# A change to a kernel

A Trainium2 kernel in Tile. Each change is traced through the code before it is run; then its result is given, and at the end why.

## The inputs

From the reference program:

~~~python
kernel_name = 'mk_adaln_ffn_d1_seqx_r4_f74301'
_drawn_inputs = setup_inputs
def setup_inputs(seed: int=0):
    np.random.seed(seed)
    _w = jnp.asarray
    def _rec_inputs():
        import jax
        import jax.numpy as jnp
        _rk = jax.random.key(seed)
        x = -1.394e-06 + 0.9999 * jax.random.normal(jax.random.fold_in(_rk, 1), (16, 256, 512), jnp.float32)
        _lenS = 256 - jax.random.randint(jax.random.fold_in(_rk, 7), (16,), 0, max(1, 256 // 4) + 1, jnp.int32)
        _lenS2 = 256 - jax.random.randint(jax.random.fold_in(_rk, 8), (16,), 0, max(1, 256 // 4) + 1, jnp.int32)
        cond_2048 = -0.00499425 + 1.0058 * jax.random.normal(jax.random.fold_in(_rk, 11), (16, 512), jnp.float32)
        return (x, cond_2048)
    x, cond_2048 = _rec_inputs()
    def _L0_cond_setup():
        import jax, jax.numpy as jnp
        import numpy as np
        B, T, D = (16, 128, 512)
        key = jax.random.key(seed)
        k0, k1, k2, k3 = jax.random.split(key, 4)
        scale = 1.0 / np.sqrt(D)
        return {'initial_state': jax.random.normal(k0, (B, D), jnp.float32), 'inputs': jax.random.normal(k1, (B, T, D), jnp.float32), 'W_ih': jax.random.normal(k2, (D, 3 * D), jnp.float32) * scale, 'W_hh': jax.random.normal(k3, (D, 3 * D), jnp.float32) * scale, 'b_ih': jnp.zeros((3 * D,), jnp.float32), 'b_hh': jnp.zeros((3 * D,), jnp.float32)}
    _L0_cond_all = _L0_cond_setup()
    _L0_cond_in = {k: v for k, v in _L0_cond_all.items() if k in ('W_ih', 'W_hh', 'b_ih', 'b_hh')}
    del _L0_cond_all
    def _L0_ffn_setup():
        import jax, jax.numpy as jnp
        import numpy as np
        IN_F, OUT_F = (512, 512)
        N_EXPERTS, RANK, TOP_K = (8, 128, 2)
        key = jax.random.key(seed)
        k_x, k_r, k_a, k_b = jax.random.split(key, 4)
        hidden_states = jax.random.normal(k_x, (4, 1024, IN_F), dtype=jnp.float32)
        router_w = jax.random.normal(k_r, (IN_F, N_EXPERTS), dtype=jnp.float32) * IN_F ** (-0.5)
        Wa = jax.random.normal(k_a, (N_EXPERTS, IN_F, RANK), dtype=jnp.float32) * IN_F ** (-0.5)
        Wb = jax.random.normal(k_b, (N_EXPERTS, RANK, OUT_F), dtype=jnp.float32) * RANK ** (-0.5)
        return {'hidden_states': hidden_states, 'router_w': router_w, 'Wa': Wa, 'Wb': Wb}
    _L0_ffn_all = _L0_ffn_setup()
    _L0_ffn_in = {k: v for k, v in _L0_ffn_all.items() if k in ('router_w', 'Wa', 'Wb')}
    del _L0_ffn_all
    return {'x': x, 'cond_2048': cond_2048, 'L0_cond_W_ih': _L0_cond_in['W_ih'], 'L0_cond_W_hh': _L0_cond_in['W_hh'], 'L0_cond_b_ih': _L0_cond_in['b_ih'], 'L0_cond_b_hh': _L0_cond_in['b_hh'], 'L0_ffn_router_w': _L0_ffn_in['router_w'], 'L0_ffn_Wa': _L0_ffn_in['Wa'], 'L0_ffn_Wb': _L0_ffn_in['Wb']}
def setup_inputs(seed=0):
    import zlib
    import numpy as np
    out = dict(_drawn_inputs(seed))
    spreads = {'L0_cond_b_ih': (0.0, 0.1), 'L0_cond_b_hh': (0.0, 0.1)}
    factors = {}
    for name, (base, spread) in spreads.items():
        noise = np.random.default_rng([zlib.crc32(name.encode()), seed]).standard_normal(out[name].shape)
        drawn = base * np.exp(spread * noise) if base else spread * noise
        out[name] = jnp.asarray(drawn.astype(out[name].dtype))
    for name, factor in factors.items():
        out[name] = (out[name] * factor).astype(out[name].dtype)
    return out
~~~

## The kernel

This version passes the check below. Parts that the changes do not touch are left out, as marked.

~~~python
from contextlib import ExitStack
import concourse.bass as bass
import concourse.tile as tile
from concourse import mybir
from concourse.masks import make_identity, make_upper_triangular
from concourse._compat import with_exitstack
FP = mybir.dt.float32
I32 = mybir.dt.int32
ORDER = mybir.DependencyInfo(
    mybir.DependencyClass.NoSync, mybir.DependencyReason.DATA
)
SYNC = mybir.DependencyInfo(
    mybir.DependencyClass.Sync, mybir.DependencyReason.DATA
)
AF = mybir.ActivationFunctionType
ALU = mybir.AluOpType
AX = mybir.AxisListType
PSUM = bass.MemoryType.PSUM
P = 128
TS = 8
CHUNKS = [7, 11, 7, 4]
LAG = 10
EARLY = list(range(82, 128, 4))
ROOM = {
    "ps": 3, "xg": 4, "wg": 4, "xt": 2, "at": 2, "yg": 2, "xr": 3, "a": 1, "aT": 1,
    "hc": 1, "load": 2, "copy": 1, "turn": 2, "early": 2,
}
def keep_order(tc):
    last = {}
    for ins in list(tc.nc.cur_bb.bb.instructions):
        if ins.engine in last:
            tc.add_manual_dep(ins, last[ins.engine], ORDER, reason="order")
        last[ins.engine] = ins.name
# ... lines 34 to 47 left out
):
    nc = tc.nc
    pe, dve, act, pool, sp = nc.tensor, nc.vector, nc.scalar, nc.gpsimd, nc.sync
    B, T, D = x.shape
    E, _, R = wa.shape
    NJ = D // P
    NQ = P // 32
    NB = T // TS
    NM = TS // 2
    G = 3 * D
    HE = E // 2
    const = ctx.enter_context(tc.tile_pool(name="const", bufs=1))
    xp = ctx.enter_context(tc.tile_pool(name="xp", bufs=2))
    xtp = ctx.enter_context(tc.tile_pool(name="xtp", bufs=3))
    stp = ctx.enter_context(tc.tile_pool(name="stp", bufs=3))
    rwp = ctx.enter_context(tc.tile_pool(name="rwp", bufs=2))
    chk = ctx.enter_context(tc.tile_pool(name="chk", bufs=2))
    slb = ctx.enter_context(tc.tile_pool(name="slb", bufs=4))
    dram = ctx.enter_context(
        tc.tile_pool(name="dram", bufs=2, space=bass.MemoryType.DRAM)
    )
    dramc = ctx.enter_context(
        tc.tile_pool(name="dramc", bufs=1, space=bass.MemoryType.DRAM)
    )
    moe = ctx.enter_context(tc.tile_pool(name="moe", bufs=2))
    ps_g = ctx.enter_context(tc.tile_pool(name="ps_g", bufs=1, space=PSUM))
    ps_b = ctx.enter_context(tc.tile_pool(name="ps_b", bufs=3, space=PSUM))
    ps_r = ctx.enter_context(tc.tile_pool(name="ps_r", bufs=1, space=PSUM))
    def big(name):
        return ps_b.tile([P, 512], FP, tag="big", name=name)
    xs = {}
    def load_x(i):
        xt = xp.tile([P, NM, P], FP, tag="x", name=f"x_{i}")
        for j in range(NJ):
            for s in range(2):
                p0 = 32 * j + 16 * s
                sp.dma_start(
                    xt[p0 : p0 + B],
                    x[:, i * TS + s : (i + 1) * TS : 2, j * P : (j + 1) * P],
                )
        xs[i] = xt
    load_x(0)
    h0 = const.tile([P, P], FP, name="h0")
    dve.memset(h0, 0.0)
    for j in range(NJ):
        act.dma_start(
            h0[32 * j + 16 : 32 * j + 32, :], cond[:, j * P : (j + 1) * P]
        )
    b_rows = {}
    for side, src in enumerate((b_ih, b_hh)):
        for g in (0, 2, 1):
            tag = ("xg", "wbg")[side]
            b_rows[side, g] = slb.tile([1, D], FP, tag=tag, name=f"b_{side}_{g}")
            act.dma_start(b_rows[side, g], src[None, g * D : (g + 1) * D])
    def load_w(name, src):
        w = const.tile([P, NQ, G], FP, name=name)
        for q in range(NQ):
            for j in range(NJ):
                d0 = j * P + q * 32
                sp.dma_start(w[32 * j : 32 * j + 32, q, :], src[d0 : d0 + 32, :])
        return w
    wih = load_w("wih", w_ih)
    whh = load_w("whh", w_hh)
    load_x(1)
    wr_sb = const.tile([P, NQ, E], FP, name="wr_sb")
    wa_sb = const.tile([P, NQ, E, R], FP, name="wa_sb")
    for j in range(NJ):
        sp.dma_start(
            wr_sb[32 * j : 32 * j + 32, :, :],
            router_w[j * P : (j + 1) * P, :].rearrange("(q c) e -> c q e", c=32),
        )
        for q in range(NQ):
# ... lines 120 to 124 left out
    wb_sb = const.tile([P, E, D], FP, name="wb_sb")
    sp.dma_start(wb_sb, wb.rearrange("e r f -> r e f"))
    zero = const.tile([P, 512], FP, name="zero")
    pool.memset(zero, 0.0)
    ones = const.tile([P, 1], FP, name="ones")
    pool.memset(ones, 1.0)
    half = const.tile([P, 1], FP, name="half")
    pool.memset(half, 0.5)
    ident = const.tile([P, P], FP, name="ident")
    make_identity(nc, ident)
    upper = const.tile([P, P], FP, name="upper")
    make_upper_triangular(nc, upper, val=1.0, diag=False)
    ones_sq = const.tile([P, P], FP, name="ones_sq")
    pool.memset(ones_sq, 1.0)
    KM = max(CHUNKS)
    SM = max((2 * P * k + (P - 1) * E) // P for k in CHUNKS)
    pages = const.tile([P, KM], FP, name="pages")
    for k in range(KM):
        pool.memset(pages[:, k : k + 1], float(P * k))
    count = const.tile([P, SM], FP, name="count")
    for k in range(SM):
        pool.memset(count[:, k : k + 1], float(k))
    before = const.tile([P, E, E], FP, name="before")
    pool.memset(before, 0.0)
    for e in range(1, E):
        pool.memset(before[:, e, 0:e], 1.0)
    x_slots = [
        dramc.tile([SM * P, D], FP, name=f"x_slots_{n}") for n in range(2)
# ... lines 153 to 157 left out
    def clear(n, k):
        ins = sp.dma_start(x_slots[n][k * P : (k + 1) * P, :], zero).ins
        x_users[n].append(ins.name)
    hists = []
    for n in range(3):
        hist = const.tile([P, TS, NQ, 48], FP, name=f"hist_{n}")
        pool.memset(hist, 0.0)
        hists.append(hist)
    rt = ps_r.tile([P, 512], FP, name="rt")
    pe.matmul(rt, lhsT=zero[:, 0:P], rhs=zero, start=True, stop=True)
    banks = []
    for n in range(2):
        pair = []
        for what in ("rn", "z"):
            g = ps_g.tile([P, 512], FP, name=f"{what}_{n}")
            for j in range(NJ):
                pe.matmul(
                    g[32 * j : 32 * j + 32, :], lhsT=zero[:, 0:32], rhs=zero,
                    start=True, stop=True,
                )
            pair.append(g)
        banks.append(pair)
    bias = const.tile([P, 4, P], FP, name="bias")
    bias_ps = big("bias_ps")
    for n, parts in enumerate((((0, 0), (1, 0)), ((1, 2),), ((0, 2),), ((0, 1), (1, 1)))):
        for k, (side, g) in enumerate(parts):
            for j in range(NJ):
                pe.matmul(
                    bias_ps[32 * j : 32 * j + 32, n * P : (n + 1) * P],
                    lhsT=ones_sq[0:1, 0:32],
                    rhs=b_rows[side, g][:, j * P : (j + 1) * P],
                    start=(k == 0), stop=(k == len(parts) - 1),
                )
    act.copy(bias.rearrange("p g d -> p (g d)"), bias_ps)
    xts = {}
    early = {}
    seeds = []
    def seed(m):
        if m < T // 2:
            src = early.pop(m) if m in EARLY else bias
            for n, b in enumerate((src[:, 0:3, :], src[:, 3:4, :])):
                b = b.rearrange("p g d -> p (g d)")
                ins = act.copy(banks[m % 2][n][:, 0 : b.shape[1]], b).ins
                if seeds:
                    tc.add_manual_dep(ins, seeds[-1].name, SYNC, reason="seen")
                seeds.append(ins)
    def trans_x(m):
        if m < T // 2 and m not in EARLY:
            xt = xtp.tile([P, NQ, 32], FP, tag="xT", name=f"xT_{m}")
            dve.transpose(
                xt.rearrange("p q c -> p (q c)"), xs[m // NM][:, m % NM, :]
            )
            xts[m] = xt
    def gate_in(m, q, seen=None):
        if m in EARLY:
            return
        w = wih[:, q, :].rearrange("p (g j d) -> p g j d", g=3, j=NJ)
        rn, zb = banks[m % 2]
        for j in range(NJ):
            pe.matmul(
                rn[32 * j : 32 * j + 32, 0 : 3 * P].rearrange(
                    "p (g d) -> p g d", g=3
                )[:, 0:3:2, :],
                lhsT=xts[m][:, q, :], rhs=w[:, 0:3:2, j, :],
                start=False, stop=(q == NQ - 1), skip_group_check=True,
            )
        for j in range(NJ):
            ins = pe.matmul(
                zb[32 * j : 32 * j + 32, 0:P],
                lhsT=xts[m][:, q, :], rhs=w[:, 1, j, :],
                start=False, stop=(q == NQ - 1), skip_group_check=True,
            ).ins
            if seen is not None and j == 0:
                tc.add_manual_dep(ins, seen.name, SYNC, reason="seen")
    def softmax(i, lg, nrm):
        rn = moe.tile([P, 1], FP, tag="rn", name=f"rn_{i}")
        dve.tensor_scalar_max(rn, nrm, 2e-12)
        dve.reciprocal(rn, rn)
        ls = moe.tile([P, E], FP, tag="ls", name=f"ls_{i}")
        dve.tensor_scalar_mul(ls, lg[:, 0:E], rn)
        mx = moe.tile([P, 1], FP, tag="mx", name=f"mx_{i}")
        dve.reduce_max(mx, ls, axis=AX.X)
        dve.tensor_scalar_mul(mx, mx, -1.0)
        ex = moe.tile([P, E], FP, tag="ex", name=f"ex_{i}")
        sm = moe.tile([P, 1], FP, tag="sm", name=f"sm_{i}")
        act.activation(ex, ls, AF.Exp, bias=mx, accum_out=sm)
        return ex, sm
    def top2(i, ex, sm, mask, cb):
        pr = moe.tile([P, 14], FP, tag="pr", name=f"pr_{i}")
        pool.memset(pr[:, E:14], 2.0)
        rs = moe.tile([P, 1], FP, tag="rs", name=f"rs_{i}")
        dve.reciprocal(rs, sm)
        dve.tensor_scalar_mul(pr[:, 0:E], ex, rs)
        m8 = moe.tile([P, 8], FP, tag="m8", name=f"m8_{i}")
        dve.max(m8, pr)
        rp = moe.tile([P, 14], FP, tag="rp", name=f"rp_{i}")
        dve.match_replace(rp, m8, pr, -1.0)
        s2 = moe.tile([P, 1], FP, tag="s2", name=f"s2_{i}")
# ... lines 256 to 259 left out
    class Piece:
        def __init__(self, gap=1, cost=0.0, pe=(), then=(), takes="", gives=""):
            self.gap, self.cost = gap, cost
            self.pe, self.then = list(pe), list(then)
            self.takes, self.gives = takes.split(), gives.split()
    def tokens(h, q, c):
        b0 = 16 + 4 * c
        return h[:, :, q, b0 : b0 + 4].rearrange("p t b -> p b t")
    def router(h):
        for q in range(NQ):
            for c in range(NJ):
                pe.matmul(
                    rt[32 * c : 32 * c + E, 0:32].rearrange("p (b t) -> p b t", t=TS),
                    lhsT=wr_sb[:, q, :], rhs=tokens(h, q, c),
                    start=(q == 0), stop=(q == NQ - 1),
                )
    class Early:
        def __init__(self, m):
            self.m = m
        def load(self):
            m = self.m
            self.x = slb.tile([P, D], FP, tag="yg1", bufs=2, name=f"xe_{m}")
            for j in range(NJ):
                for s in range(2):
                    p0 = 32 * j + 16 * s
                    sp.dma_start(
                        self.x[p0 : p0 + B, 0:P],
                        x[:, 2 * m + s, j * P : (j + 1) * P],
                    )
        def turn(self):
            self.xt = slb.tile([P, NQ, 32], FP, tag="at", bufs=2, name=f"xTe_{self.m}")
            dve.transpose(self.xt.rearrange("p q c -> p (q c)"), self.x[:, 0:P])
        def into(self, what, q):
            if what == "rn" and q == 0:
                self.ps = big(f"gi_{self.m}").rearrange("p (g d) -> p g d", g=4)
            w = wih[:, q, :].rearrange("p (g j d) -> p g j d", g=3, j=NJ)
            for j in range(NJ):
                g = self.ps[32 * j : 32 * j + 32]
                if what == "rn":
                    pe.matmul(
                        g[:, 0:3:2, :], lhsT=self.xt[:, q, :], rhs=w[:, 0:3:2, j, :],
                        start=(q == 0), stop=(q == NQ - 1),
                    )
                else:
                    pe.matmul(
                        g[:, 3, :], lhsT=self.xt[:, q, :], rhs=w[:, 1, j, :],
                        start=(q == 0), stop=(q == NQ - 1),
                    )
        def keep(self):
            gi = slb.tile([P, 4, P], FP, tag="yg0", bufs=2, name=f"ge_{self.m}")
            act.copy(gi[:, 0, :], self.ps[:, 0, :])
            act.copy(gi[:, 2:4, :], self.ps[:, 2:4, :])
            pool.tensor_copy(gi[:, 1, :], bias[:, 1, :])
            pool.tensor_add(gi[:, 0, :], gi[:, 0, :], bias[:, 0, :])
            pool.tensor_add(gi[:, 2:4, :], gi[:, 2:4, :], bias[:, 2:4, :])
            self.gi = gi
        def store(self):
            self.dram = dramc.tile([P, 4, P], FP, name=f"gd_{self.m}")
            sp.dma_start(self.dram, self.gi)
            at_step(2 * self.m - 16, self.back)
        def back(self):
            early[self.m] = moe.tile([P, 4, P], FP, tag="gl", name=f"gl_{self.m}")
            sp.dma_start(early[self.m], self.dram)
        def plan(self):
            pieces = [
                Piece(then=[("load",)], takes="early"),
                Piece(gap=2, then=[("turn",)], takes="at"),
            ] + [
                Piece(gap=0, cost=c, pe=[("into", what, q)])
                for what, c in (("rn", 0.43), ("z", 0.22))
                for q in range(NQ)
            ] + [Piece(then=[("store",)], gives="early")]
            pieces[2].gap, pieces[2].takes = 1, ["ps"]
            pieces[9].then, pieces[9].gives = [("keep",)], ["ps", "at"]
            return pieces
    class Chunk:
        def __init__(self, c, k):
            self.c, self.k = c, k
            self.n_slabs = (2 * P * k + (P - 1) * E) // P
            self.mask = chk.tile([P, KM + 1, E], FP, tag="mask", name=f"mask_{c}")
            self.pre = chk.tile([P, KM + 1, E], FP, tag="pre", name=f"pre_{c}")
            self.cb = chk.tile([P, KM, E], FP, tag="cb", name=f"cb_{c}")
            pool.memset(self.pre[:, 0, :], 0.0)
            pool.memset(self.mask[:, k, :], 0.0)
            self.x = x_slots[c % 2]
            self.y = dramc.tile([self.n_slabs * P, D], FP, name=f"y_slots_{c}")
            self.rows = []
            self.scatters, self.loads = [], []
        def ranks(self):
# ... lines 349 to 351 left out
            pe.matmul(
                ps[:, 0 : n + E], lhsT=ones_sq,
                rhs=self.pre[:, 0 : k + 1, :].rearrange("p k e -> p (k e)"),
                start=True, stop=False,
            )
            pe.matmul(
                ps[:, 0 : n + E], lhsT=upper,
                rhs=self.mask[:, 0 : k + 1, :].rearrange("p k e -> p (k e)"),
                start=False, stop=True,
            )
            self.rank = chk.tile([P, KM + 1, E], FP, tag="rank", name=f"rk_{c}")
# ... lines 363 to 366 left out
        def places(self):
            c, k, S = self.c, self.k, self.n_slabs
            full = chk.tile([P, E, KM], FP, tag="full", name=f"full_{c}")
            dve.tensor_tensor(
                full[:, :, 0:k],
                self.rank[:, k, :, None].broadcast_to([P, E, k]),
                pages[:, None, 0:k].broadcast_to([P, E, k]),
                ALU.is_gt,
            )
            t8 = chk.tile([P, E], FP, tag="t8", name=f"t8_{c}")
            dve.reduce_sum(t8, full[:, :, 0:k], axis=AX.X)
            self.t8 = t8
        def places2(self):
            c, k, t8 = self.c, self.k, self.t8
            tri = chk.tile([P, E, E], FP, tag="tri", name=f"tri_{c}")
# ... lines 382 to 384 left out
            first = chk.tile([P, E], FP, tag="first", name=f"first_{c}")
            dve.reduce_sum(first, tri, axis=AX.X)
            slot = chk.tile([P, KM, E], FP, tag="slot", name=f"slot_{c}")
# ... lines 388 to 396 left out
        def places3(self):
            c, k, sv = self.c, self.k, self.sv
            self.hi = chk.tile([P, KM], FP, tag="hi", name=f"hi_{c}")
            dve.reduce_max(self.hi[:, 0:k], sv, axis=AX.X)
            lo = chk.tile([P, KM], FP, tag="lo", name=f"lo_{c}")
# ... lines 402 to 404 left out
            for v, what in ((self.hi, "ihi"), (lo, "ilo")):
                ix = chk.tile([P, KM], I32, tag=what, bufs=3, name=f"{what}_{c}")
# ... lines 407 to 410 left out
        def experts(self):
            c, k, S = self.c, self.k, self.n_slabs
            end = chk.tile([P, E], FP, tag="end", name=f"end_{c}")
            dve.tensor_add(end, self.first, self.t8)
            past = chk.tile([P, SM, E - 1], FP, tag="past", name=f"past_{c}")
# ... lines 416 to 421 left out
            ef = chk.tile([P, SM], FP, tag="ef", name=f"ef_{c}")
            dve.reduce_sum(ef[:, 0:S], past[:, 0:S, :], axis=AX.X)
            self.expert = chk.tile([P, SM], I32, tag="expert", name=f"expert_{c}")
            dve.tensor_copy(self.expert[:, 0:S], ef[:, 0:S])
        def weights(self):
            c, k = self.c, self.k
            eq = chk.tile([P, KM, E], FP, tag="eq", name=f"eq_{c}")
# ... lines 429 to 433 left out
            whi = chk.tile([P, KM], FP, tag="whi", bufs=3, name=f"whi_{c}")
            dve.reduce_sum(whi[:, 0:k], eq[:, 0:k, :], axis=AX.X)
            wlo = chk.tile([P, KM], FP, tag="wlo", bufs=3, name=f"wlo_{c}")
# ... lines 437 to 439 left out
        def fetch(self, k):
            ht = moe.tile([P, D], FP, tag="ht2", bufs=2, name=f"ht2_{self.c}_{k}")
            sp.dma_start(ht, self.rows[k].rearrange("b t d -> (b t) d"))
            self.ht = getattr(self, "ht", {})
            self.ht[k] = ht
        def scatter(self, k):
            for ix in self.idx:
                ins = pool.indirect_dma_start(
                    out=self.x[:, :],
                    out_offset=bass.IndirectOffsetOnAxis(ap=ix[:, k : k + 1], axis=0),
# ... lines 450 to 458 left out
                for name in x_users[self.c % 2]:
                    tc.add_manual_dep(ins, name, SYNC, reason="slots")
                self.scatters.append(ins.name)
        def plan(self):
            k = self.k
            pieces = [
                Piece(gap=7, cost=0.9, pe=[("ranks",)],
                      then=[("places",), ("places2",)]),
                Piece(then=[("places3",)]),
                Piece(then=[("experts",)]),
                Piece(then=[("weights",)]),
            ] + [Piece() for _ in range(k - 2)]
            pieces[0].then[:0] = [("fetch", m) for m in range(2)]
            for m in range(k):
                pieces[2 + m].then.append(("scatter", m))
                if m + 2 < k:
                    pieces[2 + m].then.append(("fetch", m + 2))
            return pieces
    class Route:
        def __init__(self, i, hist, rows, chunk, k):
            self.i, self.hist, self.rows = i, hist, rows
            self.chunk, self.k = chunk, k
        def keep(self):
            hd = dram.tile([B, TS, D], FP, tag="H", bufs=14, name=f"H_{self.i}")
            for j in range(NJ):
                for s in range(2):
                    p0 = 32 * j + 16 * s
                    sp.dma_start(
                        hd[:, s:TS:2, j * P : (j + 1) * P],
                        self.rows[p0 : p0 + B, s:TS:2, :],
                    )
            self.chunk.rows.append(hd)
        def fetch(self):
            self.ht = moe.tile([P, D], FP, tag="ht", name=f"ht_{self.i}")
            sp.dma_start(
                self.ht, self.chunk.rows[self.k].rearrange("b t d -> (b t) d")
            )
        def logits(self):
            router(self.hist)
        def soft0(self):
            self.lg = moe.tile([P, 32], FP, tag="lgs", name=f"lg_{self.i}")
            dve.transpose(self.lg, rt[:, 0:32])
        def norm(self):
            i = self.i
            ss = moe.tile([P, 1], FP, tag="ss", name=f"ss_{i}")
            act.activation(self.ht, self.ht, AF.Square, accum_out=ss)
            self.nrm = moe.tile([P, 1], FP, tag="nrm", name=f"nrm_{i}")
            pool.tensor_tensor(self.nrm, ss, half, ALU.pow)
        def soft1(self):
            self.ex, self.sm = softmax(self.i, self.lg, self.nrm)
        def soft2(self):
            ch, k = self.chunk, self.k
            top2(self.i, self.ex, self.sm, ch.mask[:, k, :], ch.cb[:, k, :])
            pool.tensor_add(ch.pre[:, k + 1, :], ch.pre[:, k, :], ch.mask[:, k, :])
        def plan(self):
            return [
                Piece(then=[("keep",)]),
                Piece(cost=0.35, pe=[("logits",)], then=[("fetch",), ("soft0",)]),
                Piece(gap=2, then=[("norm",)]),
                Piece(then=[("soft1",)]),
                Piece(then=[("soft2",)]),
            ]
    class Slab:
        def __init__(self, chunk, n):
            self.chunk, self.n = chunk, n
            self.name = f"{chunk.c}_{n}"
        def load(self):
            n, ch = self.n, self.chunk
            self.xg = slb.tile([P, P // 32, P], FP, tag="xg", name=f"xg_{self.name}")
            for j in range(NJ):
                ins = sp.dma_start(
                    self.xg[32 * j : 32 * j + 32],
                    ch.x[n * P : (n + 1) * P, j * P : (j + 1) * P].rearrange(
                        "(g s) d -> s g d", s=32
                    ),
                ).ins
                for name in ch.scatters:
                    tc.add_manual_dep(ins, name, SYNC, reason="slots")
                ch.loads.append(ins.name)
            if n == ch.n_slabs - 1:
                x_users[ch.c % 2] = ch.loads
        def weights(self):
# ... lines 541 to 544 left out
            self.wa = slb.tile([P, NQ, R], FP, tag="wag", name=f"wag_{self.name}")
            self.wb = slb.tile([P, D], FP, tag="wbg", name=f"wbg_{self.name}")
# ... lines 547 to 553 left out
        def turn(self):
            self.xt = slb.tile([P, NQ, P], FP, tag="xgT", bufs=2, name=f"xgT_{self.name}")
            dve.transpose(
                self.xt.rearrange("p q (g s) -> p g q s", s=32),
                self.xg.rearrange("p g (q c) -> p g q c", c=32),
            )
        def down(self, n):
            if n == 0:
                self.ps = big(f"at_ps_{self.name}")
            for q in (2 * n, 2 * n + 1):
                for c in range(NJ):
                    c32 = slice(32 * c, 32 * c + 32)
                    pe.matmul(
                        self.ps[c32, 0:P], lhsT=self.wa[:, q, c32],
                        rhs=self.xt[:, q, :], start=(q == 0), stop=(q == NQ - 1),
                    )
        def mid(self):
            self.at = slb.tile([P, P], FP, tag="at", bufs=2, name=f"at_{self.name}")
            act.copy(self.at, self.ps[:, 0:P])
        def up(self, n):
            if n == 0:
                self.ps = big(f"y_ps_{self.name}")
            half = slice(n * (D // 2), (n + 1) * (D // 2))
            for c in range(NJ):
                c32 = slice(32 * c, 32 * c + 32)
                pe.matmul(
                    self.ps[c32, half], lhsT=self.at[:, c32], rhs=self.wb[:, half],
                    start=True, stop=True,
                )
        def store(self):
            n = self.n
            y = slb.tile([P, D], FP, tag="y", bufs=2, name=f"y_{self.name}")
            act.copy(y, self.ps)
            sp.dma_start(self.chunk.y[n * P : (n + 1) * P, :], y)
        def plan(self):
            return [
                Piece(then=[("load",)], takes="xg load", gives="load"),
                Piece(gap=2, then=[("weights",)], takes="wg copy", gives="copy"),
                Piece(gap=2, then=[("turn",)], takes="xt turn", gives="xg turn"),
                Piece(cost=0.43, pe=[("down", 0)], takes="ps"),
                Piece(gap=0, cost=0.43, pe=[("down", 1)], then=[("mid",)],
                      takes="at", gives="ps xt"),
                Piece(cost=0.43, pe=[("up", 0)], takes="ps"),
                Piece(gap=0, cost=0.43, pe=[("up", 1)], then=[("store",)],
                      gives="ps wg at"),
            ]
    class Combine:
        def __init__(self, i, chunk, k):
            self.i, self.chunk, self.k = i, chunk, k
        def load(self):
            i, ch = self.i, self.chunk
            self.xr = moe.tile([P, D], FP, tag="xr", bufs=3, name=f"xr_{i}")
            sp.dma_start(self.xr, x[:, i * TS : (i + 1) * TS, :])
            self.y = []
            for n, ix in enumerate(ch.idx):
                y = slb.tile([P, D], FP, tag=f"yg{n}", bufs=2, name=f"yg_{i}_{n}")
                pool.indirect_dma_start(
                    out=y[:, :],
                    out_offset=None,
                    in_=ch.y[:, :],
                    in_offset=bass.IndirectOffsetOnAxis(
                        ap=ix[:, self.k : self.k + 1], axis=0
                    ),
                    bounds_check=ch.n_slabs * P - 1,
                    oob_is_err=False,
                )
                self.y.append(y)
        def add(self, n):
            i, k, o = self.i, self.k, self.xr
            dve.scalar_tensor_tensor(
                o, self.y[n], self.chunk.w[n][:, k : k + 1], o, ALU.mult, ALU.add
            )
            if n:
                sp.dma_start(out[:, i * TS : (i + 1) * TS, :], o)
        def plan(self):
            return [
                Piece(then=[("load",)], takes="xr yg"),
                Piece(gap=3, then=[("add", 0)], takes="turn", gives="turn"),
                Piece(then=[("add", 1)], takes="turn", gives="turn xr yg"),
            ]
    class Moe:
        def __init__(self, i, hist):
            self.i, self.hist = i, hist
            self.ps = {}
        def prep(self):
            i = self.i
            self.hc = moe.tile([P, NQ, P], FP, tag="hc", bufs=1, name=f"hc_{i}")
            for q in range(NQ):
                pool.tensor_copy(
                    self.hc[:, q, :].rearrange("p (b t) -> p b t", t=TS),
                    self.hist[:, :, q, 16:32].rearrange("p t b -> p b t"),
                )
            self.sq = moe.tile([P, NQ, P], FP, tag="a", bufs=1, name=f"sq_{i}")
            pool.tensor_mul(self.sq, self.hc, self.hc)
        def load(self):
            i = self.i
            self.xr = moe.tile([P, D], FP, tag="xr", bufs=3, name=f"xr_{i}")
            sp.dma_start(self.xr, x[:, i * TS : (i + 1) * TS, :])
        def route(self):
            router(self.hist)
            for q in range(NQ):
                for c in range(NJ):
                    pe.matmul(
                        rt[32 * c : 32 * c + 1, 32:64],
                        lhsT=ones, rhs=self.sq[:, q, 32 * c : 32 * c + 32],
                        start=(q == 0), stop=(q == NQ - 1),
                    )
        def soft1(self):
            i = self.i
            self.lg = moe.tile([P, 2, 32], FP, tag="lg", name=f"lg_{i}")
            dve.transpose(self.lg.rearrange("p n e -> p (n e)"), rt[:, 0:64])
            self.nrm = moe.tile([P, 1], FP, tag="nrm", name=f"nrm_{i}")
            pool.tensor_tensor(self.nrm, self.lg[:, 1, 0:1], half, ALU.pow)
        def soft2(self):
            self.ex, self.sm = softmax(self.i, self.lg[:, 0, :], self.nrm)
        def soft3(self):
            i = self.i
            mask = moe.tile([P, E], FP, tag="mask", name=f"mask_b{i}")
            self.cb = moe.tile([P, E], FP, tag="cb", name=f"cb_b{i}")
            top2(i, self.ex, self.sm, mask, self.cb)
            self.a = moe.tile([P, E, R], FP, tag="a", bufs=1, name=f"a_{i}")
            self.aT = moe.tile([P, E, P], FP, tag="aT", bufs=1, name=f"aT_{i}")
        def down(self, s, q):
            if q == 0:
                self.ps["a", s] = big(f"a_ps_{self.i}_{s}")
            for c in range(NJ):
                c32 = slice(32 * c, 32 * c + 32)
                pe.matmul(
# ... lines 682 to 689 left out
        def scale(self, s):
            e4 = slice(s * HE, (s + 1) * HE)
            dve.tensor_mul(
                self.a[:, e4, :],
                self.ps.pop(("a", s)).rearrange("p (e r) -> p e r", e=HE),
                self.cb[:, e4, None].broadcast_to([P, HE, R]),
            )
        def trans(self, s):
            ps = big(f"aT_ps_{self.i}_{s}")
            for k in range(HE):
                pe.transpose(
                    ps[:, k * P : (k + 1) * P], self.a[:, s * HE + k, :], ident
                )
            self.ps["t", s] = ps
        def evict(self, s):
            act.copy(
                self.aT[:, s * HE : (s + 1) * HE, :].rearrange("p e t -> p (e t)"),
                self.ps.pop(("t", s)),
            )
        def up(self, e):
            if e == 0:
                self.ps["o"] = big(f"o_ps_{self.i}")
            for c in range(NJ):
                c32 = slice(32 * c, 32 * c + 32)
                pe.matmul(
                    self.ps["o"][c32, :],
                    lhsT=self.aT[:, e, c32],
                    rhs=wb_sb[:, e, :],
                    start=(e == 0),
                    stop=(e == E - 1),
                )
        def store(self):
            i = self.i
            dve.tensor_add(self.xr, self.ps.pop("o"), self.xr)
            sp.dma_start(out[:, i * TS : (i + 1) * TS, :], self.xr)
        def plan(self):
            pieces = [
                Piece(then=[("prep",)], takes="hc a"),
                Piece(cost=0.6, pe=[("route",)], then=[("soft1",)], gives="a"),
                Piece(cost=0.86, pe=[("down", 0, 0)], then=[("soft2",)], takes="ps"),
                Piece(cost=0.86, pe=[("down", 0, 1)], then=[("soft3",)], takes="a"),
                Piece(gap=0, cost=0.86, pe=[("down", 0, 2)]),
                Piece(gap=0, cost=0.86, pe=[("down", 0, 3)], then=[("scale", 0)],
                      gives="ps"),
            ] + [Piece(gap=0, cost=0.86, pe=[("down", 1, q)]) for q in range(NQ)] + [
                Piece(cost=0.6, pe=[("trans", 0)], then=[("evict", 0)],
                      takes="ps aT", gives="ps"),
                Piece(cost=0.6, pe=[("trans", 1)], then=[("evict", 1)],
                      takes="ps", gives="ps a hc"),
            ] + [Piece(gap=0, cost=0.86, pe=[("up", e)]) for e in range(E)]
            pieces[6].takes = ["ps"]
            pieces[9].then, pieces[9].gives = [("scale", 1)], ["ps"]
            pieces[12].gap, pieces[12].takes = 1, ["ps"]
            pieces[14].then, pieces[14].takes = [("load",)], ["xr"]
            pieces[19].then, pieces[19].gives = [("store",)], "ps aT xr".split()
            return pieces
    def h_in(hist, t):
        return hist[:, t, :, 0:32] if t % 2 == 0 else hist[:, t, :, 16:48]
    def step(i, t, hT, hrow, rows, first=None):
        rn, zb = banks[(i * NM + t // 2) % 2]
        def new(what, bufs=3):
            return stp.tile([P, P], FP, tag=what, bufs=bufs, name=f"{what}_{i}_{t}")
        def w(q, j):
            return whh[:, q, :].rearrange("p (g j d) -> p g j d", g=3, j=NJ)[:, :, j, :]
        def into_rn(q):
            for j in range(NJ):
                pe.matmul(
                    rn[32 * j : 32 * j + 32, 0 : 2 * P].rearrange(
                        "p (g d) -> p g d", g=2
                    ),
                    lhsT=hT[:, q, :], rhs=w(q, j)[:, 0:3:2, :],
                    start=False, stop=(q == NQ - 1), skip_group_check=True,
                )
        def into_z(q):
            for j in range(NJ):
                pe.matmul(
                    zb[32 * j : 32 * j + 32, 0:P],
                    lhsT=hT[:, q, :], rhs=w(q, j)[:, 1, :],
                    start=False, stop=(q == NQ - 1), skip_group_check=True,
                )
        if first is not None:
            for q in range(NQ):
                first(q)
                into_rn(q)
                into_z(q)
        else:
            for q in range(NQ):
                into_rn(q)
        r = new("r", 4)
        act.activation(r, rn[:, 0:P], AF.Tanh, scale=0.5)
        if first is None:
            for q in range(NQ):
                into_z(q)
        z = new("z", 4)
        seen = act.activation(z, zb[:, 0:P], AF.Tanh, scale=0.5).ins
        n = new("n")
        dve.scalar_tensor_tensor(n, r, 1.0, rn[:, P : 2 * P], ALU.add, ALU.mult)
        dve.scalar_tensor_tensor(n, n, 0.5, rn[:, 2 * P : 3 * P], ALU.mult, ALU.add)
        act.activation(n, n, AF.Tanh)
        zh = new("zh", 2)
        dve.scalar_tensor_tensor(zh, z, 1.0, hrow, ALU.add, ALU.mult)
        m = new("m", 2)
        dve.scalar_tensor_tensor(m, z, 1.0, n, ALU.subtract, ALU.mult)
        hn = rows[:, t, :]
        dve.scalar_tensor_tensor(hn, zh, 0.5, m, ALU.mult, ALU.subtract)
        hist = hists[i % 3]
        lo = 16 if t % 2 == 0 else 0
        dve.transpose(
            hist[:, t, :, lo : lo + 32], hn.rearrange("p (q c) -> p q c", q=NQ)
        )
        return h_in(hist, t), seen
    def back(hT, name):
        hrow = stp.tile([P, P], FP, tag="h", name=name)
        dve.transpose(hrow.rearrange("p (q c) -> p q c", q=NQ), hT)
        return hrow
    dve.tensor_scalar_mul(h0, h0, 2.0)
    h0T = const.tile([P, NQ, 48], FP, name="h0T")
    pool.memset(h0T, 0.0)
    dve.transpose(h0T[:, :, 0:32], h0.rearrange("p (q c) -> p q c", q=NQ))
    hT = h0T[:, :, 16:48]
    hrow = back(hT, "h_first")
    trans_x(0)
    trans_x(1)
    seed(0)
    seed(1)
    for m, q in [(0, q) for q in range(NQ)] + [(1, q) for q in range(NQ - 1)]:
        gate_in(m, q)
    def arrive(q):
        cut = 2 * D
        dve.tensor_scalar_mul(whh[:, q, 0:cut], whh[:, q, 0:cut], 0.5)
        act.mul(whh[:, q, cut:G], whh[:, q, cut:G], 0.5)
        if q:
            idle = big(f"idle_{q}")
            for _ in range(2):
                for j in range(NJ):
                    pe.matmul(
                        idle[32 * j : 32 * j + 32, :], lhsT=zero[:, 0:32], rhs=zero,
                        start=True, stop=True,
                    )
    agents = []
    starts = {}
    room = dict(ROOM)
    ends = [TS * sum(CHUNKS[: c + 1]) for c in range(len(CHUNKS))]
    ready = [e + LAG + k for e, k in zip(ends, CHUNKS)]
    n_slabs = [(2 * P * k + (P - 1) * E) // P for k in CHUNKS]
    def at_step(n, make):
        starts.setdefault(n, []).append(make)
    def begin(agent, rank, by=None):
        agent.place, agent.by = rank, by
        agent.todo = agent.plan()
        agent.since = now
        agents.append(agent)
        agents.sort(key=lambda a: a.place)
    chunks = []
    def slabs(c):
        ch = chunks[c]
        by = ready[c + 1] + 5 if c + 1 < len(CHUNKS) else T + 2
        ch.left = n_slabs[c]
        for n in range(n_slabs[c]):
            begin(Slab(ch, n), 1 + c, by)
    def combines(ch):
        k0 = ends[ch.c] // TS - ch.k
        for n in range(ch.k):
            at_step(
                now + 1 + n * (3 if now < T - TS else 1),
                lambda n=n: begin(Combine(k0 + n, ch, n), 8),
            )
    for c, k in enumerate(CHUNKS):
        at_step(ends[c] - k * TS, lambda c=c, k=k: chunks.append(Chunk(c, k)))
        at_step(ready[c], lambda c=c: slabs(c))
    at_step(2, lambda: [begin(Early(m), 20) for m in EARLY])
    for n in range(2):
        for k in range(n_slots[n]):
            at_step(6 + k + n * n_slots[0], lambda n=n, k=k: clear(n, k))
    credit = 0.0
    def choose(spare):
        nonlocal credit
        rates = {}
        for a in agents:
            if a.by is not None:
                rates[a.by] = rates.get(a.by, 0.0) + sum(p.cost for p in a.todo)
        credit += sum(r / max(1, by - now) for by, r in rates.items())
        credit = min(credit, 1.3) if now <= T else 3.5
        spent = 0.0
        picked = []
        stuck = set()
        for a in agents:
            gap = now - a.since
            while a.todo and a.todo[0].gap <= gap:
                p = a.todo[0]
                key = (a.place, len(a.todo)) if a.place else None
                if key in stuck or any(room[x] < 1 for x in p.takes):
                    break
                if p.cost and a.by is not None:
                    if spent + p.cost > spare and credit < 0.5 * p.cost:
                        break
                    credit -= p.cost
                if isinstance(a, Early) and spent + p.cost > spare:
                    break
                spent += p.cost
                for x in p.takes:
                    room[x] -= 1
                picked.append((a, p))
                a.todo.pop(0)
                a.since = now
                gap = 0
            if a.todo and a.place:
                stuck.add((a.place, len(a.todo)))
        return picked
    def advance(phase, picked):
        for a, p in picked:
            for what, *args in (p.then if phase else p.pe):
                getattr(a, what)(*args)
            if phase:
                for x in p.gives:
                    room[x] += 1
        if phase:
            for a in [a for a in agents if not a.todo]:
                agents.remove(a)
                if isinstance(a, Slab):
                    a.chunk.left -= 1
                    if not a.chunk.left:
                        combines(a.chunk)
    def new_rows(i):
        rows = rwp.tile([P, TS, P], FP, tag="rows", name=f"rows_{i}")
        dve.memset(rows[0:1, 0, 0:1], 0.0)
        return rows
    n_sparse = sum(CHUNKS)
    now = 0
    rows_next = new_rows(0)
    for i in range(NB):
        rows, rows_next = rows_next, None
        for t in range(TS):
            for make in starts.pop(now, []):
                make()
            now += 1
            m = i * NM + t // 2
            hT, seen = step(i, t, hT, hrow, rows, arrive if now == 1 else None)
            if m == 0:
                if t == 0:
                    gate_in(1, NQ - 1, seen)
            elif m + 1 < T // 2:
                q = 0 if t % 2 == 0 else 2
                gate_in(m + 1, q)
                gate_in(m + 1, q + 1, seen)
            picked = choose(1.8 if m + 1 in EARLY else 0.5)
            advance(0, picked)
            hrow = back(hT, f"h_{i}_{t}")
            advance(1, picked)
            if t % 2 == 0:
                trans_x(m + 2)
            else:
                seed(m + 2)
            if t == 3 and i + 2 < NB:
                load_x(i + 2)
            if t == TS - 2:
                rows_next = new_rows(i + 1)
        if i < n_sparse:
            ch = chunks[-1]
            k = i - (ends[ch.c] // TS - ch.k)
            begin(Route(i, hists[i % 3], rows, ch, k), 0)
            if k == ch.k - 1:
                begin(ch, 0)
        else:
            begin(Moe(i, hists[i % 3]), 10 + i, T + 4)
    while agents or starts:
        for make in starts.pop(now, []):
            make()
        now += 1
        picked = choose(0.0)
        advance(0, picked)
        advance(1, picked)
    keep_order(tc)
_INS = [
# ... lines 964 to 973 left out
_OUTS = [((16, 256, 512), "float32")]
def kernel(**inputs):
# ... lines 976 to 982 left out
    for name in _INS:
        a = _np.ascontiguousarray(inputs[name])
        arrays[f"in_{name}_dram"] = a
        args.append(
            nc.dram_tensor(
# ... lines 988 to 990 left out
    for i, (shape, dtype) in enumerate(_OUTS):
        dt = _mybir.dt.from_np(_np.dtype(dtype))
        args.append(nc.dram_tensor(f"out_{i}_dram", shape, dt, kind="ExternalOutput").ap())
# ... lines 994 to 996 left out
    got = tuple(r.results[0][f"out_{i}_dram"] for i in range(len(_OUTS)))
    return got[0]
~~~

## The check

Each version is built for the chip and then run in the instruction-level simulator with its race detector on. The run must end, and the outputs must be finite and agree with the reference within bounds. A version can fail by a data race, a semaphore race, a deadlock, NaN or inf, wrong values, a read of memory that it has not written, or a refusal by the build. The simulator fills memory that was never written with NaN and refuses most reads of bytes that still belong to an earlier tile. Tile gives a tile its slot at its first write; tiles of one tag take their slots in the order in which the code first writes them, while other ready work may be reordered; a deadlock over slots is found when the kernel is built.

## Change 1, to the kernel above

~~~diff
--- before.py
+++ after.py
@@ -20,7 +20,8 @@
 TS = 8
 CHUNKS = [7, 11, 7, 4]
 LAG = 10
-EARLY = list(range(82, 128, 4))
+EARLY = [84, 85, 86, 87] + list(range(91, 128, 4))
+HEAD = [2, 3]
 ROOM = {
     "ps": 3, "xg": 4, "wg": 4, "xt": 2, "at": 2, "yg": 2, "xr": 3, "a": 1, "aT": 1,
     "hc": 1, "load": 2, "copy": 1, "turn": 2, "early": 2,
@@ -76,8 +77,8 @@
     def big(name):
         return ps_b.tile([P, 512], FP, tag="big", name=name)
     xs = {}
-    def load_x(i):
-        xt = xp.tile([P, NM, P], FP, tag="x", name=f"x_{i}")
+    def load_x(i, pool=xp, tag="x"):
+        xt = pool.tile([P, NM, P], FP, tag=tag, name=f"x_{i}")
         for j in range(NJ):
             for s in range(2):
                 p0 = 32 * j + 16 * s
@@ -107,6 +108,7 @@
                 sp.dma_start(w[32 * j : 32 * j + 32, q, :], src[d0 : d0 + 32, :])
         return w
     wih = load_w("wih", w_ih)
+    load_x(EARLY[0] // NM, slb, "xg")
     whh = load_w("whh", w_hh)
     load_x(1)
     wr_sb = const.tile([P, NQ, E], FP, name="wr_sb")
@@ -194,7 +196,7 @@
     seeds = []
     def seed(m):
         if m < T // 2:
-            src = early.pop(m) if m in EARLY else bias
+            src = early.pop(m) if m in EARLY + HEAD else bias
             for n, b in enumerate((src[:, 0:3, :], src[:, 3:4, :])):
                 b = b.rearrange("p g d -> p (g d)")
                 ins = act.copy(banks[m % 2][n][:, 0 : b.shape[1]], b).ins
@@ -202,14 +204,14 @@
                     tc.add_manual_dep(ins, seeds[-1].name, SYNC, reason="seen")
                 seeds.append(ins)
     def trans_x(m):
-        if m < T // 2 and m not in EARLY:
+        if m < T // 2 and m not in EARLY + HEAD:
             xt = xtp.tile([P, NQ, 32], FP, tag="xT", name=f"xT_{m}")
             dve.transpose(
                 xt.rearrange("p q c -> p (q c)"), xs[m // NM][:, m % NM, :]
             )
             xts[m] = xt
     def gate_in(m, q, seen=None):
-        if m in EARLY:
+        if m in EARLY + HEAD:
             return
         w = wih[:, q, :].rearrange("p (g j d) -> p g j d", g=3, j=NJ)
         rn, zb = banks[m % 2]
@@ -278,6 +280,8 @@
             self.m = m
         def load(self):
             m = self.m
+            if m in EARLY[:4]:
+                return
             self.x = slb.tile([P, D], FP, tag="yg1", bufs=2, name=f"xe_{m}")
             for j in range(NJ):
                 for s in range(2):
@@ -287,8 +291,13 @@
                         x[:, 2 * m + s, j * P : (j + 1) * P],
                     )
         def turn(self):
-            self.xt = slb.tile([P, NQ, 32], FP, tag="at", bufs=2, name=f"xTe_{self.m}")
-            dve.transpose(self.xt.rearrange("p q c -> p (q c)"), self.x[:, 0:P])
+            m = self.m
+            self.xt = slb.tile([P, NQ, 32], FP, tag="at", bufs=2, name=f"xTe_{m}")
+            if m in HEAD + EARLY[:4]:
+                rows = xs[m // NM][:, m % NM, :]
+            else:
+                rows = self.x[:, 0:P]
+            dve.transpose(self.xt.rearrange("p q c -> p (q c)"), rows)
         def into(self, what, q):
             if what == "rn" and q == 0:
                 self.ps = big(f"gi_{self.m}").rearrange("p (g d) -> p g d", g=4)
@@ -306,13 +315,16 @@
                         start=(q == 0), stop=(q == NQ - 1),
                     )
         def keep(self):
-            gi = slb.tile([P, 4, P], FP, tag="yg0", bufs=2, name=f"ge_{self.m}")
+            tag, bufs = ("xg", 4) if self.m in HEAD else ("yg0", 2)
+            gi = slb.tile([P, 4, P], FP, tag=tag, bufs=bufs, name=f"ge_{self.m}")
             act.copy(gi[:, 0, :], self.ps[:, 0, :])
             act.copy(gi[:, 2:4, :], self.ps[:, 2:4, :])
             pool.tensor_copy(gi[:, 1, :], bias[:, 1, :])
             pool.tensor_add(gi[:, 0, :], gi[:, 0, :], bias[:, 0, :])
             pool.tensor_add(gi[:, 2:4, :], gi[:, 2:4, :], bias[:, 2:4, :])
             self.gi = gi
+            if self.m in HEAD:
+                early[self.m] = gi
         def store(self):
             self.dram = dramc.tile([P, 4, P], FP, name=f"gd_{self.m}")
             sp.dma_start(self.dram, self.gi)
@@ -331,6 +343,7 @@
             ] + [Piece(then=[("store",)], gives="early")]
             pieces[2].gap, pieces[2].takes = 1, ["ps"]
             pieces[9].then, pieces[9].gives = [("keep",)], ["ps", "at"]
+            pieces[1].gap = 0 if self.m in EARLY[:4] else 3
             return pieces
     class Chunk:
         def __init__(self, c, k):
@@ -812,20 +825,27 @@
     trans_x(1)
     seed(0)
     seed(1)
-    for m, q in [(0, q) for q in range(NQ)] + [(1, q) for q in range(NQ - 1)]:
-        gate_in(m, q)
+    for m in (0, 1):
+        for q in range(NQ):
+            gate_in(m, q)
+    head = [Early(m) for m in HEAD]
+    for agent in head:
+        agent.turn()
+    for what in ("rn", "z"):
+        for q in range(NQ):
+            head[0].into(what, q)
+    head[0].keep()
     def arrive(q):
         cut = 2 * D
         dve.tensor_scalar_mul(whh[:, q, 0:cut], whh[:, q, 0:cut], 0.5)
         act.mul(whh[:, q, cut:G], whh[:, q, cut:G], 0.5)
-        if q:
-            idle = big(f"idle_{q}")
-            for _ in range(2):
-                for j in range(NJ):
-                    pe.matmul(
-                        idle[32 * j : 32 * j + 32, :], lhsT=zero[:, 0:32], rhs=zero,
-                        start=True, stop=True,
-                    )
+        if q == 1:
+            for n in range(NQ):
+                head[1].into("rn", n)
+        elif q == 2:
+            for n in range(NQ):
+                head[1].into("z", n)
+            head[1].keep()
     agents = []
     starts = {}
     room = dict(ROOM)
@@ -857,7 +877,7 @@
     for c, k in enumerate(CHUNKS):
         at_step(ends[c] - k * TS, lambda c=c, k=k: chunks.append(Chunk(c, k)))
         at_step(ready[c], lambda c=c: slabs(c))
-    at_step(2, lambda: [begin(Early(m), 20) for m in EARLY])
+    at_step(0, lambda: [begin(Early(m), 20) for m in EARLY])
     for n in range(2):
         for k in range(n_slots[n]):
             at_step(6 + k + n * n_slots[0], lambda n=n, k=k: clear(n, k))
@@ -925,14 +945,11 @@
             now += 1
             m = i * NM + t // 2
             hT, seen = step(i, t, hT, hrow, rows, arrive if now == 1 else None)
-            if m == 0:
-                if t == 0:
-                    gate_in(1, NQ - 1, seen)
-            elif m + 1 < T // 2:
+            if 0 < m and m + 1 < T // 2:
                 q = 0 if t % 2 == 0 else 2
                 gate_in(m + 1, q)
                 gate_in(m + 1, q + 1, seen)
-            picked = choose(1.8 if m + 1 in EARLY else 0.5)
+            picked = choose(1.8 if m == 0 or m + 1 in EARLY + HEAD else 0.5)
             advance(0, picked)
             hrow = back(hT, f"h_{i}_{t}")
             advance(1, picked)
@@ -940,7 +957,7 @@
                 trans_x(m + 2)
             else:
                 seed(m + 2)
-            if t == 3 and i + 2 < NB:
+            if t == 3 and i + 2 < NB and i + 2 not in xs:
                 load_x(i + 2)
             if t == TS - 2:
                 rows_next = new_rows(i + 1)
~~~

### Trace

1. Hunks in order.
- `EARLY` becomes 84, 85, 86, 87, then 91, 95, …, 127 (14 entries, 12 before). `HEAD = [2, 3]` is new.
- `load_x` gains `pool` and `tag` parameters.
- `load_x(21, slb, "xg")` is inserted on SP between `wih` and `whh`.
- `seed`, `trans_x` and `gate_in` treat `HEAD` like `EARLY`.
- `Early.load` returns at once for 84..87, and `turn` reads `xs[m // NM]` for them and for `HEAD`.
- `keep` puts `HEAD` results in tag "xg" and in `early[m]`.
- `pieces[1].gap` is 0 or 3.
- Prologue: `gate_in(1, 3)` moves forward, m=2 is computed before step 0, and m=3 inside `arrive`, replacing the idle matmuls.
- The agents begin at step 0, spare is 1.8 during m=0, and `load_x(21)` in the loop is skipped.

2. `load_x(i, pool=xp, tag="x")`: the parameter hides the engine name `pool`, but the body uses it only for `pool.tile`. The new tile is [128, 4, 128] fp32, 2048 bytes per partition, the same as `xg_*`. Row m sits at `[:, m % 4, :]`, holding times 2m and 2m+1 through the `s` split. For 84..87 this is `xs[21]`, written before any turn. Names and layout agree.

3. Does tag "xg" (4 slots) run out? First writes are `b_0_0`, `b_0_2`, `b_0_1`, `x_21`, then `ge_2`, `ge_3`, then the slabs from step 73. `ge_2` needs `b_0_0` released, which the bias matmuls do before it. `ge_3` needs `b_0_2`, released by the same matmuls. The first slab takes `b_0_1`'s slot. One that takes the slot of `x_21` needs `x_21` read. Early agents move at one 0.43 piece or two 0.22 pieces a step even at spare 0.5, so four of them finish turning within a few tens of steps, before 73. `ge_2` and `ge_3` are read by `seed(2)` at step 1 and `seed(3)` at step 3. The front of the kernel closes.

4. Tag "at" (2 slots): `xTe_2` and `xTe_3` are followed by `xTe_84`, whose slot frees once `head[0]`'s matmuls are done. PSUM tag "big" (3 slots) gets `bias_ps`, `gi_2`, `gi_3`. The fourth tile reuses `bias_ps`'s slot after `act.copy`. In `gi_3`, all "rn" matmuls precede the "z" ones, so the z `start` clears bits only after the rn sums are finished. That agrees with the Trainium skill's page on PSUM: `first_mm` clears bits over the bank and quadrants, not data. The step's own matmuls between them go to `banks`, which are other tiles.

5. `seed(2)` pops `early[2]`, set in `head[0].keep()`. `seed(3)` pops `early[3]`, set in `arrive(2)` during step 0. `gate_in(2, …)` and `gate_in(3, …)` return, so there is no KeyError on `xts`. Removing the call with `seen` leaves `gate_in(1, 3)` before the steps; its target `banks[1]` was seeded by `seed(1)` before it. No wrong order appears.

6. Now the way back from DRAM. `store` registers `at_step(2 * self.m - 16, self.back)`. `back` allocates `moe.tile(..., tag="gl")` with no `bufs`, and `moe` has `bufs=2`. The reader is `seed(m)`, called as `seed(m + 2)` on an odd t; for tile m that is loop trip 2m-3, where `now` has become 2m-2.
- Before the change: m=82 back at 148, 86 at 156, 90 at 164; `seed(82)` is in trip 161. The third tile comes after the first reader, so two slots suffice.
- After: m=84 back at 152, 85 at 154, 86 at 156, 87 at 158; `seed(84)` is in trip 165 (now=166).

So `gl_86` is first written at 156 while `gl_84` and `gl_85` both hold slots. Its DMA must wait for `seed(84)`, traced nine trips later.

7. Is that only a delay? `back` issues `sp.dma_start(early[self.m], self.dram)` on SP. `keep_order(tc)` walks the instructions and links every instruction to the previous one of its engine, so SP cannot pass later DMAs in front of the blocked one, and ACT likewise keeps code order. The question becomes whether anything on ACT, DVE or PE before `seed(84)` needs an SP DMA issued after trip 156.

8. Block i=19 covers trips 152..159. Since 19 < 29 (`n_sparse`), `Route(19)` begins with since=160. Its pieces have gap 1, 1, 2, with no `takes` and no `by`, so nothing holds them back:
- now=161: `keep`, SP stores of rows to `H_19`.
- now=162: `fetch`, `sp.dma_start(self.ht, …)`.
- now=164: `norm`, `act.activation(self.ht, self.ht, AF.Square, accum_out=ss)`.

The ACT copies of `seed(84)` are at now=166, after `norm` in ACT order.

9. The cycle: the SP load of `gl_86` waits for release of `gl_84`; that release waits for ACT `seed(84)`; `seed(84)` is behind ACT `norm(19)`; `norm(19)` waits for `ht_19` from SP; that fetch is behind the load of `gl_86`. Could a different slot be free? Tiles before `gl_84` under this tag: none, since `HEAD` does not use it. Both slots are taken by 84 and 85, whose only readers are `seed(84)` and `seed(85)`, both at 166 or later. Could `back(86)` be registered later than 156? Its store comes within the early part of the run, because the agents start at step 0 and advance at spare 0.5, and the single agent order keeps 84..87 first. It fires at 156.

10. Could the link in `keep_order` be too weak to bind? It is NoSync, but it still orders the instructions on their engine, and SP runs its own stream in order. Nothing printed lifts it.

11. Remaining places. `load_x(22)` in trip 163 takes the slot of `x_20`, whose transposes are in earlier trips; `x_21` is not in `xp`. From m=91 on, back is at 166, 174, …, eight apart, and fits two slots again. `2 * 127 + 1 = 255` is inside T=256. `Early` tiles in "yg0" and "yg1" are still limited by `early: 2`. Lines left out in `scatter`, `weights`, `top2` and others do not touch tag "gl" in any printed use.

12. Weighing: the front of the kernel, the new "xg" tenants and the PSUM groups all close. The one fault is four consecutive reloads against a two-slot tag with engine order pinned. It does not depend on timing, since every edge is a slot, data or pinned-order edge. The build's scheduling should find that `gl_86` cannot get a slot, so a deadlock is expected, before any numerical result exists.

Verdict before the run: it deadlocks (chance of passing: 4 in 100).

### Result

The version deadlocked.

~~~text
DeadlockException: Deadlock detected!
Tile gl_86_13862 (needed by I-13863, InstDMACopy from kernel.py::334) is waiting for a slot of tag 'gl' of pool 'moe' (bufs=2); all of that tag's slots are held by gl_84_13467, gl_85_13694.
If the tiles on a line above must be live at the same time, raise bufs= for their tag or give some of them another tag.
  line 1011, in kernel: with _tile.TileContext(nc) as tc:
~~~

## Trying a fix

Steps 6 to 9 found this fault: the message's `gl_86` waits while `gl_84` and `gl_85` hold both slots of `bufs=2`. The repair must reload tile m only after `seed(m - 2)`, in trip 2m-7; a larger `bufs` would cost 2048 bytes per partition per slot.

~~~diff
--- before.py
+++ after.py
@@ -329,5 +329,5 @@
             self.dram = dramc.tile([P, 4, P], FP, name=f"gd_{self.m}")
             sp.dma_start(self.dram, self.gi)
-            at_step(2 * self.m - 16, self.back)
+            at_step(2 * self.m - 6, self.back)
         def back(self):
             early[self.m] = moe.tile([P, 4, P], FP, tag="gl", name=f"gl_{self.m}")
~~~

Reloads of 84 to 87 now come at 162, 164, 166 and 168. `seed(84)` is in trip 165 and `seed(85)` in 167, so each reload meets a free slot; 91 follows at 176. Every reload still precedes its reader by three trips, and no space is added. The remaining risk is a fault behind the deadlock: a race among the moved tiles, or the Early agents overlapping the combines in "yg0" and "yg1". Chance of passing: 80 in 100.

The patched version passed the check.

The run confirms that the later reloads close the fault for the check; it was not run on a chip. The patch cures the fault, and the change keeps all its hunks. It shortens the lead: a reload now leads its reader by 3 trips, where 13 stood before. "The repair must reload" is too strong: `bufs=4` on `gl` would also supply the slots, if SBUF has the room.

## Why change 1 failed

The rule that decides the case is that a tag with two slots holds two live tiles, and that a tile takes its slot at its first write, in code order; a third tile alone would only wait, and the pinned engine orders of step 9 turn that wait into a cycle. It comes from the stated Tile rule, the code and the message.

The `store` line was harmless before because the entries of `EARLY` stood 4 apart: the tiles came back eight trips apart, and the third one came after the first reader.

On a chip. The build stops while the instructions are being ordered, so no program exists and nothing reaches a chip.

The trace in hindsight. The forecast was right. Step 6 decided it and steps 7 to 9 closed the cycle; recounted, their trips hold.

Step 11 is false in "From m=91 on, back is at 166, 174, …, eight apart, and fits two slots again". At trip 166 the readers of 85, 86 and 87 are still ahead (167, 169, 171), so `gl_91` did not fit either. From 95 on it fits; in the patched version 91 returns at 176.

Step 11 also says that `load_x(22)` "takes the slot of `x_20`": in rotation it is the slot of `x_19`, and both are free by trip 163.

The pass of the patched version settles steps 3 to 5 for the simulator.

To carry over. When a change makes spaced items consecutive, recount for each item the trip of its first write against the trip of its last read. Compare the number live with the tag's `bufs`, above all where the code pins the order of each engine.
